# A change to a kernel

A Trainium2 kernel in raw Bass. Each change is traced through the code before it is run; then its result is given, and at the end why.

## The inputs

The reference program's inputs, by name, type and shape:

~~~text
x: float32 [100000, 128]
src: int32 [25000]
dst: int32 [25000]
edge_attr_50: float32 [25000, 50]
edge_weight: float32 [25000]
L0_gnn_W_n2m: float32 [128, 64]
L0_gnn_W_edge: float32 [50, 64]
L0_gnn_W_q: float32 [64, 64]
L0_gnn_b_q: float32 [64]
L0_gnn_W_k: float32 [64, 64]
L0_gnn_b_k: float32 [64]
L0_gnn_W_v: float32 [64, 64]
L0_gnn_b_v: float32 [64]
L0_gnn_W_e: float32 [64, 64]
L0_gnn_W_skip: float32 [64, 64]
L0_gnn_b_skip: float32 [64]
L0_gnn_W_beta: float32 [192, 1]
L0_gnn_W_m2n: float32 [64, 128]
L1_gnn_w1: float32 [128, 128]
L1_gnn_w2: float32 [128, 128]
L1_gnn_b: float32 [128]
~~~

## The kernel

This version passes the check below. Parts that the changes do not touch are left out, as marked.

~~~python
from contextlib import ExitStack
import concourse.bass as bass
from concourse import mybir
F32 = mybir.dt.float32
BF16 = mybir.dt.bfloat16
I32 = mybir.dt.int32
ALU = mybir.AluOpType
ACT = mybir.ActivationFunctionType
AX_X = mybir.AxisListType.X
P = 128
D = 128
DM = 64
R = 50
# ... lines 14 to 17 left out
U = 4
# ... lines 19 to 24 left out
def wait(eng, sem, value):
    if not (isinstance(value, int) and value <= 0):
        eng.wait_ge(sem, value)
def live(k, lag, n):
    return not isinstance(k, int) or 0 <= k - lag < n
def back(k, u, it, lag):
    return k - lag, (u - lag) % U, it + (u - lag) // U
def uses(n, slot):
    return -(-(n - slot) // U)
def run_steps(eng, n, lag, step):
    first, whole = max(1, -(-lag // U)), (n - 1) // U
    for k in range(first * U):
        step(k, k % U, k // U)
    with eng.Fori(first, whole) as it:
        for u in range(U):
# ... lines 40 to 46 stand in the diff
    T = -(-E // (P * U)) * U
    EP = P * T
    G = -(-N // (GN * U)) * U
    assert G == T and G * GN - N < GN and EP - E < T
    VLAST = T - (EP - E)
    T2 = T // 2
    T4 = T // NJ
    G1 = T2 // 2
    GC = G1 + 8
    UV = 12
    h_tab = nc.dram_tensor("h_tab", (N, D), F32, kind="Internal").ap()
    h_two = nc.dram_tensor("h_two", (GC * GN, D), F32, kind="Internal").ap()
    hd_scr = nc.dram_tensor("hd_scr", (T2, P, 2 * D), F32, kind="Internal").ap()
# ... lines 60 to 65 stand in the diff
    with ExitStack() as ctx:
        def sb(name, shape, dt=F32):
            return ctx.enter_context(nc.sbuf_tensor(name, shape, dt))
        def sem(name):
            return ctx.enter_context(nc.semaphore(name))
        pt = ctx.enter_context(nc.psum_tensor("pt", [P, 2, 512], F32))
# ... lines 72 to 79 stand in the diff
        scan_buf = sb("scan_buf", [P, H * (4 * T + 1)])
        def scan_part(first, n):
            return scan_buf[:, H * first:H * (first + n)].rearrange("p (h t) -> p h t", h=H)
        rmax = scan_part(0, T + 1)
# ... lines 84 to 90 left out
        ones_t = sb("ones_t", [P, T])
        ew_t = sb("ew_t", [P, T])
        gidx = sb("gidx", [P, T, 2], I32)
        sidx = sb("sidx", [P, T], I32)
# ... lines 95 to 105 stand in the diff
        xg = sb("xg", [P, U, GN])
        alpha_row = alpha[:, :, :].rearrange("p h t -> p (h t)")
        hd2 = [alpha_row[:, 2 * D * i:2 * D * (i + 1)] for i in range(3)]             + [ring_b[:, 2:4, :].rearrange("p a f -> p (a f)")]
        stats_b = sb("stats_b", [P, U, 2, 3])
# ... lines 110 to 132 left out
        ident = sb("ident", [P, P])
        a_kv = sb("a_kv", [P, 2 * DM])
        a_q = sb("a_q", [P, DM])
        b_kvq = sb("b_kvq", [P, 3 * DM])
# ... lines 137 to 141 left out
        w1_sb = sb("w1_sb", [P, D])
        w2_sb = sb("w2_sb", [P, D])
        bias_x2 = bias3[:, 0:D + 1].rearrange("p (a n) -> p a n", a=1).to_broadcast([P, 2, D + 1])
        bias_z4 = bias3[:, 2 * D + 1:3 * D + 1].rearrange("p (a n) -> p a n", a=1).to_broadcast([P, NJ, D])
        n2mT = hpre[0:DM, 0, 0:D]
        kvq_w = hpre[0:DM, 0, D:D + 3 * DM]
        e_w = hpre[0:DM, 0, 320:384]
        skip_w = hpre[0:DM, 0, 384:448]
        edgeT = hpre[0:DM, 0, 448:448 + R]
        m2n_w = hpre[0:DM, 1, 0:D]
        beta_w = hpre[0:DM, 1, 128:131]
        bskip = hpre[0:DM, 1, 132:133]
        wnsT = hpre[0:DM, 1, 136:264]
        brow = hout_own[0:1, 0, 0:3 * D + 1]
# ... lines 156 to 158 left out
        d_int = [val[:, 1, c, :].bitcast(I32) for c in range(3)]
        s_int = val[:, 1, 3, :].bitcast(I32)
# ... lines 161 to 163 left out
        pad_i = val[0:1, 1, 9, 0:P].bitcast(I32)
        zrows = big[0:EP - E, 0:R]
        dst_all = big[:, 0:EP]
        CH = EP // 8
# ... lines 168 to 172 left out
        drop = val[:, 1, 10, :]
        drop_p = val[:, 1, 11, 0:1]
        drop_row = val[0:1, 1, 12, 0:P]
        drop_i = val[0:1, 1, 13, 0:1].bitcast(I32)
        one_dst, one_src, one_ew = (q_sb[:, 0, i:i + 1] for i in range(3))
        sum_a = hpre[:, 0, 0:D]
        sum_b = hpre[:, 0, D:2 * D]
        keepT = hpre[:, 0, 2 * D:3 * D]
        cumT = hpre[:, 1, 0:P + 1]
# ... lines 182 to 191 stand in the diff
            "lv_b1", "rs_b1", "h_b1", "na_b1",
            "h_cp", "agg_b2", "run_b2", "t_d2", "hT_d2", "mm_d2", "u_d2", "bn_d2", "lv_d2", "rs_d2", "out_d2", "na_d2",
            "ag_c", "t_c", "tc_c", "mm_c", "u_c", "bn_c", "lv_c", "rs_c", "z_c")}
        ring = {n: [sem(f"{n}{u}") for u in range(U)] for n in (
            "xs_in", "xd_in", "ea_in", "xg_in", "xgT_in", "h_st",
            "hd_st", "h_sc", "hs_in", "hg_in", "z_st", "hd_in", "z_sc")}
        last = T // U * 16
        n0 = N - GN
        def node0(g):
            return n0 if isinstance(g, int) and g == G - 1 else g * GN
        def rows_of(tab, g):
            b = node0(g)
            if isinstance(b, int):
                return tab[b:b + GN, :].rearrange("(p j) f -> p (j f)", j=NJ)
            return tab[bass.ds(b, GN), :].rearrange("(p j) f -> p (j f)", j=NJ)
        def store_group(eng, tab, st, j, ju):
            if isinstance(j, int) and j == G - 1:
                for q in range(U):
                    eng.wait_ge(ring[st][q], last - (16 if q == ju else 0))
            eng.dma_start(rows_of(tab, j), hout[ju]).then_inc(ring[st][ju], 16)
# ... lines 212 to 220 left out
        def h_uses(g):
            return 16 * (g // U + 1) if g < G1 else 16 * ((g - G1) // UV + 1)
        def bank_of(g):
            return (g - G1 + 1) % 2 if g >= G1 else 0
# ... lines 225 to 256 stand in the diff
            for i in range(3):
# ... lines 258 to 281 stand in the diff
                if U <= g < G1:
                    sp.wait_ge(S["u_d2"], g - U + 1)
                elif g >= G1 + UV:
                    sp.wait_ge(S["u_d2"], g - UV + 1)
                if g == G1:
                    sp.wait_ge(S["os_b1"], T2)
                if g == GC:
                    for q in range(U):
                        sp.wait_ge(ring["h_sc"][q], 32 * uses(T2, q))
                sp.dma_start(h_rows(g), rows_of(h_two if g < GC else h_tab, g)).then_inc(h_sem(g), 16)
            for g in range(GC):
                sp.dma_start(rows_of(h_two, g), rows_of(h_tab, g)).then_inc(S["h_cp"], 16)
            sp.wait_ge(S["h_cp"], 16 * GC)
            sp.wait_ge(S["mm_d1"], G)
            sp.wait_ge(S["pre_d1"], G)
# ... lines 297 to 308 left out
            for q in range(U):
                sp.wait_ge(ring["hd_st"][q], 16 * uses(T2, q))
# ... lines 311 to 321 left out
        def _(gp):
            gp.memset(ident[:, :], 0.0).then_inc(S["id0"], 1)
            gp.wait_ge(S["id0"], 1)
            gp.affine_select(out=ident[:, :], in_=ident[:, :], compare_op=ALU.not_equal, fill=1.0, base=0,
                             pattern=[[-1, P]], channel_multiplier=1).then_inc(S["id1"], 1)
# ... lines 327 to 332 stand in the diff
                gp.memset(ea_in[:, 0, :], 0.0).then_inc(S["g_one"], 1)
                gp.wait_ge(S["g_one"], 1)
                gp.wait_ge(S["ranked"], 1)
                top_edge, top_place = gp.to_reg(E - 1), gp.to_reg(E)
                def send(t, last_row, seen):
                    col = lambda a: a[:, bass.ds(t, 1)]
                    gp.dma_start(ea_in[0:P - 1, 0, :], ea[0:(P - 1) * T, :].rearrange("(p t) r -> p t r", t=T)
                                 [:, bass.ds(t, 1), :].rearrange("p a r -> p (a r)")).then_inc(S["g_ea"], 16)
                    if last_row:
                        gp.dma_start(ea_in[P - 1:P, 0, :], ea[bass.ds(t + (P - 1) * T, 1), :]).then_inc(S["g_ea"], 16)
                    gp.tensor_copy(idx2[:, 0, 0:1], col(rank_i)).then_inc(S["g_one"], 1)
                    gp.tensor_copy(idx2[:, 0, 1:2], col(rank1_i)).then_inc(S["g_one"], 1)
                    gp.tensor_copy(one_dst.bitcast(I32), col(d_int[0])).then_inc(S["g_one"], 1)
                    gp.tensor_copy(one_src.bitcast(I32), col(s_int)).then_inc(S["g_one"], 1)
                    gp.tensor_copy(one_ew, col(ew_t)).then_inc(S["g_one"], 1)
                    gp.wait_ge(S["g_one"], 1 + 5 * (t + 1))
                    gp.wait_ge(S["g_ea"], seen + (32 if last_row else 16))
                    gp.sem_inc(S["issued"], 1)
                    for tab, one, i, top in ((src_tab[:, :], one_src.bitcast(I32), 0, top_edge),
                                             (ew_tab[:, :], one_ew, 0, top_edge),
                                             (ea_s[:, :], ea_in[:, 0, :], 0, top_edge),
                                             (dst_tab[:, :], one_dst.bitcast(I32), 1, top_place)):
                        gp.indirect_dma_start(out=tab, in_=one, in_offset=None, bounds_check=top, oob_is_err=False,
                                              out_offset=bass.IndirectOffsetOnAxis(ap=idx2[:, 0, i:i + 1], axis=0))\
                            .then_inc(S["g_out"], 16)
                    gp.wait_ge(S["g_out"], 64 * (t + 1))
                with gp.Fori(0, VLAST) as t:
                    send(t, True, 32 * t)
                with gp.Fori(VLAST, T) as t:
                    send(t, False, 16 * t + 16 * VLAST)
                gp.dma_start(s_int[0:P - 1, :], src_s[0:1, 0:(P - 1) * T].rearrange("a (p t) -> (a p) t", t=T))\
                    .then_inc(S["g_back"], 16)
                gp.dma_start(s_int[P - 1:P, 0:VLAST], src_s[0:1, (P - 1) * T:E]).then_inc(S["g_back"], 16)
                gp.dma_start(ew_t[0:P - 1, :], ew_s[0:1, 0:(P - 1) * T].rearrange("a (p t) -> (a p) t", t=T))\
                    .then_inc(S["g_back"], 16)
                gp.dma_start(ew_t[P - 1:P, 0:VLAST], ew_s[0:1, (P - 1) * T:E]).then_inc(S["g_back"], 16)
# ... lines 369 to 393 stand in the diff
                             ALU.mult).then_inc(S["sc_pool"], 1)
            for q in range(U):
                gp.wait_ge(ring["h_st"][q], last)
            gp.wait_ge(S["h_cp"], 16 * GC)
            for k in range(T2):
# ... lines 399 to 401 left out
                for i in range(2):
                    gp.indirect_dma_start(out=h_tab[:, :],
                                          out_offset=bass.IndirectOffsetOnAxis(ap=sidx[:, 2 * k + i:2 * k + i + 1], axis=0),
                                          in_=hd2[u][:, i * D:(i + 1) * D], in_offset=None, bounds_check=top_row,
                                          oob_is_err=False).then_inc(ring["h_sc"][u], 16)
            for q in range(U):
                gp.wait_ge(ring["h_sc"][q], 32 * uses(T2, q))
            gp.wait_ge(S["t_a"], T)
            gp.wait_ge(S["mm_b1"], T2)
            for k in range(T + 3):
                if k < T:
# ... lines 413 to 415 left out
                    gp.indirect_dma_start(out=ring_a[:, u, :], out_offset=None, in_=h_tab[:, :],
                                          in_offset=bass.IndirectOffsetOnAxis(ap=gidx[:, k, 0:1], axis=0))\
# ... lines 418 to 426 left out
            for k in range(T):
# ... lines 428 to 430 left out
                gp.indirect_dma_start(out=out[:, :],
                                      out_offset=bass.IndirectOffsetOnAxis(ap=sidx[:, k:k + 1], axis=0),
                                      in_=hout[q % U][:, i * D:(i + 1) * D], in_offset=None, bounds_check=top_row,
                                      oob_is_err=False).then_inc(ring["z_sc"][q % U], 16)
        @block.tensor
        def _(pe):
            pe.wait_ge(S["w_in"], 16 * 16)
            pe.matmul(pk[:, 0, 0:3 * DM], n2mT, kvq_w, start=True, stop=True).then_inc(S["wprod"], 1)
            pe.matmul(pk[0:R, 1, 0:DM], edgeT, e_w, start=True, stop=True).then_inc(S["wprod"], 1)
            pe.matmul(pt[0:DM, 0, 0:P], skip_w, n2mT, start=True, stop=True).then_inc(S["wprod"], 1)
            pe.wait_ge(S["wcopy"], 2)
            pe.matmul(pt[:, 1, 0:D + 1], wnsT, r_c[:, :], start=True, stop=True).then_inc(S["wprod"], 1)
            pe.matmul(pd[0:1, 0, 0, 0:D + 1], bskip, r_c[:, :], start=True, stop=True).then_inc(S["wprod"], 1)
# ... lines 444 to 469 stand in the diff
                        for j in (2 * b, 2 * b + 1):
# ... lines 471 to 477 stand in the diff
            pe.wait_ge(S["sc"], 2)
            pe.transpose(pt[:, 1, 0:H], cumT[0:H, 0:P], ident[0:H, 0:H]).then_inc(S["sc_pe"], 1)
            pe.wait_ge(S["sc"], 4)
            pe.transpose(pt[0:DM + H, 0, 0:P], sum_a[:, 0:DM + H], ident[:, :])
            pe.transpose(pt[0:DM + H, 0, P:2 * P], sum_b[:, 0:DM + H], ident[:, :]).then_inc(S["sc_pe"], 1)
            pe.wait_ge(S["sc"], 5)
            pe.transpose(pt[:, 1, 0:DM + H], cumT[0:DM + H, 0:P], ident[0:DM + H, 0:DM + H]).then_inc(S["sc_pe"], 1)
            pe.wait_ge(S["sc"], 6)
            def b1_turn(k):
# ... lines 487 to 489 left out
                pe.transpose(pt[:, 1, 0:P], o3[:, k % 2, :], ident[:, :]).then_inc(S["t_b1"], 1)
# ... lines 491 to 500 left out
            def d2_turn(g):
                pe.wait_ge(h_sem(g), h_uses(g))
                if g == G1:
                    pe.wait_ge(S["oT_b1"], T2)
# ... lines 505 to 537 left out
            pe.transpose(pt[:, 0, P:2 * P], sum_b, ident[:, :]).then_inc(S["sc_pe"], 1)
            pe.wait_ge(S["sc"], 8)
            pe.transpose(pt[:, 1, 0:D], cumT[:, 0:P], ident[:, :]).then_inc(S["sc_pe"], 1)
            for k in range(T4 + 1):
# ... lines 542 to 552 left out
                if k > 0:
# ... lines 554 to 559 left out
                    for i in range(NJ):
                        o = pk[:, j % 2, i * D:(i + 1) * D]
                        pe.matmul(o, xgT[:, j % 2, i * P:(i + 1) * P], w1_sb[:, :], start=False, stop=False)
                        mm = pe.matmul(o, xgT[:, 2 + j % 2, i * P:(i + 1) * P], w2_sb[:, :], start=False,
                                       stop=i == NJ - 1)
                    mm.then_inc(S["mm_c"], 1)
        def inv_std(act, spread, per, log_v, r, mv_sem, lv_sem, rs_sem, j):
            wait(act, mv_sem, j + 1)
            act.activation(log_v, spread, ACT.Ln, bias=eps_c[:, 0:1], scale=per).then_inc(lv_sem, 1)
            wait(act, lv_sem, j + 1)
            act.activation(r, log_v, ACT.Exp, scale=-0.5).then_inc(rs_sem, 1)
        def exp_minus(act, e, logit, cl_sem, em_sem, j):
            act.activation(e, logit, ACT.Relu, bias=top_c[:, 0:1]).then_inc(cl_sem, 1)
            wait(act, cl_sem, j + 1)
            act.activation(e, e, ACT.Exp, bias=top_c[:, 0:1], scale=-1.0).then_inc(em_sem, 1)
        eps_c = sb("eps_c", [P, 1])
# ... lines 576 to 581 stand in the diff
            act.activation(a_q[:, :], pk[:, 0, 2 * DM:3 * DM], ACT.Copy)
            act.wait_ge(S["wprod"], 2)
            act.activation(b_kvq[0:R, 0:DM], pk[0:R, 1, 0:DM], ACT.Copy)
            act.activation(b_kvq[0:R, DM:2 * DM], pk[0:R, 1, 0:DM], ACT.Copy)
            act.wait_ge(S["wprod"], 3)
            act.activation(wnsT, pt[0:DM, 0, 0:P], ACT.Copy).then_inc(S["wcopy"], 1)
            act.wait_ge(S["wprod"], 4)
            act.activation(w_sx[:, 0:D + 1], pt[:, 1, 0:D + 1], ACT.Copy).then_inc(S["wcopy"], 1)
            act.wait_ge(S["id1"], 1)
            act.activation(w_sx[:, D + 1:2 * D + 1], ident[:, :], ACT.Copy).then_inc(S["wcopy"], 1)
            def scale_rows(ju, n, first=0):
                for i in range(first, n):
# ... lines 594 to 599 stand in the diff
                    wait(act, S["kv_a"], j + 1)
                    wait(act, S["pr_a"], j - 1)
                    kv = pk[:, ju % 2, DM:2 * DM].rearrange("p (h c) -> p h c", h=H)
                    vo = val[:, :, :, j] if isinstance(j, int) else \
                        val[:, :, :, bass.ds(j, 1)].rearrange("p h c a -> p h (c a)")
                    act.activation(vo, kv, ACT.Copy).then_inc(S["v_a"], 1)
# ... lines 606 to 615 stand in the diff
                    exp_minus(act, em[:, u % 2, :], pd[:, u % 2, :, D], S["cl_d1"], S["em_d1"], k)
                if live(k, 3, T):
                    g, gu, itg = back(k, u, it, 3)
                    wait(act, S["nb_d1"], g + 1)
                    wait(act, ring["h_st"][gu], 16 * itg)
                    scale_rows(gu, NJ - 1)
                if live(k, 1, T):
                    wait(act, S["bn_d1"], j + 1)
                    act.activation(lv[:, ju, :, :], stats[:, ju, :, :, 2], ACT.Ln, bias=eps_c[:, 0:1], scale=1.0 / D)\
                        .then_inc(S["lv_d1"], 1)
                if live(k, 3, T):
                    scale_rows(gu, NJ, NJ - 1).then_inc(S["na_d1"], 1)
# ... lines 628 to 634 stand in the diff
            def b1_evict(k):
                act.wait_ge(S["t_b1"], k + 1)
                if k > 1:
                    act.wait_ge(S["mm_b1"], k - 1)
                act.activation(ring_b[:, k % 2, :], pt[:, 1, 0:P], ACT.Copy).then_inc(S["oT_b1"], 1)
            def b1_gate(j):
# ... lines 641 to 644 left out
                act.activation(pair[:, j % 2, :].rearrange("p (i f) -> p i f", i=2),
                               pd_bank[:, j % 2, :, D + 1:2 * D + 1], ACT.Copy).then_inc(S["xb_b1"], 1)
# ... lines 647 to 656 left out
            def d2_evict(g):
# ... lines 658 to 660 left out
                act.activation(xgT[:, g % 2, :], pt[:, bank_of(g), :], ACT.Copy).then_inc(S["hT_d2"], 1)
# ... lines 662 to 701 left out
            for k in range(T4 + 3):
                if k < T4:
# ... lines 704 to 707 left out
                    act.activation(xgT[:, u, :], pd_bank[:, u, 0, :], ACT.Copy)
                    act.activation(xgT[:, 2 + u, :], pd_bank[:, u, 1, :], ACT.Copy).then_inc(S["tc_c"], 1)
# ... lines 710 to 714 left out
        def _(dve):
            chain = [0]
            s_ch = sem("chain")
            def link(ins):
# ... lines 719 to 744 stand in the diff
            link(dve.tensor_tensor(brow_r, brow, brow_b[0:1, 0, :], ALU.subtract))
# ... lines 746 to 757 stand in the diff
                dve.wait_ge(S["g_iota"], 2)
                dve.tensor_copy(dst_all, dst_all.bitcast(I32)).then_inc(S["g_rank"], 1)
                dve.tensor_copy(jrow, jrow.bitcast(I32)).then_inc(S["g_rank"], 1)
                dve.tensor_copy(eidx, eidx.bitcast(I32)).then_inc(S["g_rank"], 1)
                dve.tensor_copy(d_f[0], d_int[0]).then_inc(S["g_rank"], 1)
                dve.memset(rank, 0.0).then_inc(S["g_rank"], 1)
                done = 5
                dve.wait_ge(S["g_rank"], done)
                for c in range(EP // CH):
                    some = dst_all[:, c * CH:(c + 1) * CH]
                    with dve.Fori(0, T) as t:
                        own, me = d_f[0][:, bass.ds(t, 1)], eidx[:, bass.ds(t, 1)]
                        dve.tensor_scalar(hits, jrow, me, None, ALU.is_lt).then_inc(S["g_rank"], 1)
                        dve.wait_ge(S["g_rank"], t * 4 + (done + 1))
                        dve.scalar_tensor_tensor(out=hits, in0=some, scalar=own, in1=hits, op0=ALU.is_equal,
                                                 op1=ALU.mult).then_inc(S["g_rank"], 1)
                        dve.wait_ge(S["g_rank"], t * 4 + (done + 2))
                        dve.scalar_tensor_tensor(out=hits, in0=some, scalar=own, in1=hits, op0=ALU.is_lt,
                                                 op1=ALU.add).then_inc(S["g_rank"], 1)
                        dve.wait_ge(S["g_rank"], t * 4 + (done + 3))
                        dve.reduce_sum(part[:, bass.ds(t, 1)], hits, AX_X).then_inc(S["g_rank"], 1)
                        dve.wait_ge(S["g_rank"], t * 4 + (done + 4))
                    done += 4 * T
                    dve.tensor_tensor(rank, rank, part, ALU.add).then_inc(S["g_rank"], 1)
                    dve.tensor_scalar(eidx, eidx, -float(CH), None, ALU.add).then_inc(S["g_rank"], 1)
                    done += 2
                    dve.wait_ge(S["g_rank"], done)
                dve.tensor_copy(rank_i, rank).then_inc(S["g_rank"], 1)
                dve.wait_ge(S["g_rank"], done + 1)
                dve.tensor_scalar(rank1_i, rank, 1.0, None, ALU.add).then_inc(S["ranked"], 1)
# ... lines 788 to 801 left out
            dve.tensor_copy(em[:, 0, 0:1], ones_t[:, 0:1]).then_inc(S["wcopy"], 1)
# ... lines 803 to 815 left out
            def step_a(k, u, it):
                if live(k, 1, T):
                    j, ju, _ = back(k, u, it, 1)
                    wait(dve, S["q_a"], j + 1)
                    dve.scalar_tensor_tensor(out=prod[:, ju % 2, :], in0=pk[:, ju % 2, 0:DM], scalar=QSCALE,
                                             in1=q_sb[:, ju % 2, :], op0=ALU.mult, op1=ALU.mult).then_inc(S["pr_a"], 1)
                if live(k, 0, T):
                    wait(dve, S["em_d1"], k + 1)
                    dve.tensor_scalar(ep[:, u % 2, :], em[:, u % 2, :], 1.0, None, ALU.add).then_inc(S["ep_d1"], 1)
                if live(k, 1, T):
                    wait(dve, S["pr_a"], j + 1)
                    ao = alpha[:, :, j:j + 1] if isinstance(j, int) else alpha[:, :, bass.ds(j, 1)]
                    dve.reduce_sum(ao, prod[:, ju % 2, :].rearrange("p (h c) -> p h c", h=H), AX_X)\
                        .then_inc(S["al_a"], 1)
                if live(k, 0, T):
                    wait(dve, S["ep_d1"], k + 1)
                    dve.reciprocal(beta[:, u % 2, :], ep[:, u % 2, :]).then_inc(S["be_d1"], 1)
                if live(k, 0, T):
                    wait(dve, ring["xg_in"][u], 16 * (it + 1))
                    wait(dve, S["na_d1"], k - U + 1)
                    wait(dve, S["be_d1"], k + 1)
                    for i in range(NJ):
                        ins = dve.scalar_tensor_tensor(
                            out=hpre[:, u, i * D:(i + 1) * D], in0=pd[:, u % 2, i, 0:D],
                            scalar=beta[:, u % 2, i:i + 1], in1=xg[:, u, i * D:(i + 1) * D],
                            op0=ALU.mult, op1=ALU.add)
                    ins.then_inc(S["pre_d1"], 1)
                if live(k, 2, T):
                    g, gu, _ = back(k, u, it, 2)
                    wait(dve, S["rs_d1"], g + 1)
                    neg_mean(gu, NJ // 2).then_inc(S["nb_d1"], 1)
                if live(k, 0, T):
                    wait(dve, S["pre_d1"], k + 1)
                    pair_stats(u, NJ // 2).then_inc(S["bn_d1"], 1)
# ... lines 850 to 868 left out
            for h in range(H):
                ins = dve.scalar_tensor_tensor(out=rmax[:, h, 1:T + 1], in0=pfar[:, :], scalar=carm[:, h:h + 1],
# ... lines 871 to 883 left out
            for h in range(H - 1):
                vh = val[:, h, :, :]
                ins = dve.tensor_tensor(vh, vh, alpha[:, h, :].rearrange("p (a t) -> p a t", a=1)
# ... lines 887 to 906 left out
            for h in range(H):
                ins = dve.scalar_tensor_tensor(out=rden[:, h, :], in0=cdec[:, h, :], scalar=carn[:, DM + h:DM + h + 1],
# ... lines 909 to 911 left out
            for h in range(H):
                for c in range(C):
                    ins = dve.scalar_tensor_tensor(out=val[:, h, c, :], in0=cdec[:, h, :],
# ... lines 915 to 917 left out
            for h in range(H):
                vh = val[:, h, :, :]
                ins = dve.tensor_tensor(vh, vh, rden[:, h, :].rearrange("p (a t) -> p a t", a=1)
# ... lines 921 to 929 left out
            def b1_mix(j):
# ... lines 931 to 940 left out
                for i in range(2):
                    ins = dve.scalar_tensor_tensor(out=hpre_b[:, ju, i * D:(i + 1) * D], in0=pd_bank[:, j % 2, i, 0:D],
# ... lines 943 to 976 left out
            def d2_rows(g):
                gu = g % U
# ... lines 979 to 1028 left out
            for k in range(T4 + 3):
                if k < T4:
                    for i in range(NJ):
                        t = NJ * k + i
                        ins = dve.scalar_tensor_tensor(out=agg[:, t, :], in0=carg, scalar=psame[:, t:t + 1],
# ... lines 1034 to 1055 left out
def kernel(**inputs):
    import numpy as _np
    import concourse.bacc as _bacc
    from concourse import mybir as _mybir
    from concourse.bass_utils import run_bass_kernel_spmd as _run
    a = {k: _np.ascontiguousarray(v) for k, v in inputs.items()}
    x = a["x"]
    n = x.shape[0]
# ... lines 1064 to 1072 stand in the diff
        "b_skip": a["L0_gnn_b_skip"].reshape(-1, 1),
        "w_beta": _np.ascontiguousarray(a["L0_gnn_W_beta"].reshape(3, DM).T), "w_m2n": a["L0_gnn_W_m2n"],
        "w_1": a["L1_gnn_w1"], "w_2": a["L1_gnn_w2"], "b_1": row(a["L1_gnn_b"]),
    }
    nc = _bacc.Bacc("TRN2", target_bir_lowering=False, num_devices=1)
    args = {k: nc.dram_tensor(f"in_{k}", v.shape, _mybir.dt.from_np(v.dtype), kind="ExternalInput").ap()
            for k, v in arrays.items()}
    out = nc.dram_tensor("out_z", _OUT[0], _mybir.dt.from_np(_np.dtype(_OUT[1])), kind="ExternalOutput").ap()
    gnn_kernel(nc, out=out, **args)
    r = _run(nc, [{f"in_{k}": v for k, v in arrays.items()}], core_ids=[0])
    return r.results[0]["out_z"]
~~~

## The check

Each version is built for the chip and then run in the instruction-level simulator with its race detector on. The run must end, and the outputs must be finite and agree with the reference within bounds. A version can fail by a data race, a semaphore race, a deadlock, NaN or inf, wrong values, a read of memory that it has not written, or a refusal by the build. The simulator fills memory that was never written with NaN and refuses most reads of bytes that still belong to an earlier tile.

## Change 1, to the kernel above

~~~diff
--- before.py
+++ after.py
@@ -40,7 +40,7 @@
             step(it * U + u, u, it)
     for k in range(whole * U, n + lag):
         step(k, k % U, k // U)
-def gnn_kernel(nc, x, xT, src, dst, ea, ew, w_n2mT, w_edgeT, w_q, b_q, w_k, b_k, w_v, b_v,
+def gnn_kernel(nc, x, xT, src, dst, ea, eaT, ew, w_n2mT, w_edgeT, w_q, b_q, w_k, b_k, w_v, b_v,
                w_e, w_skip, b_skip, w_beta, w_m2n, w_1, w_2, b_1, out):
     N = x.shape[0]
     E = src.shape[1]
@@ -60,6 +60,7 @@
     dst_tab = nc.dram_tensor("dst_s", (EP + 2, 1), I32, kind="Internal").ap()
     ea_s = nc.dram_tensor("ea_s", (EP, R), F32, kind="Internal").ap()
     ea_t = ea_s.rearrange("(p t) r -> p t r", p=P)
+    eaT_s = nc.dram_tensor("eaT_s", (T2, R, 2 * P), F32, kind="Internal").ap()
     src_tab = nc.dram_tensor("src_s", (E, 1), I32, kind="Internal").ap()
     ew_tab = nc.dram_tensor("ew_s", (E, 1), F32, kind="Internal").ap()
     dst_s, src_s, ew_s = (tab.rearrange("n a -> a n") for tab in (dst_tab, src_tab, ew_tab))
@@ -72,8 +73,9 @@
         pk = ctx.enter_context(nc.psum_tensor("pk", [P, 2, 512], F32))
         pd = ctx.enter_context(nc.psum_tensor("pd", [P, 2, NJ, 256], F32))
         pd_bank = pd[:, :, :, :].rearrange("p s (b j) n -> p s b (j n)", b=2)
-        big = sb("big", [P, D * T])
-        xdT_all = big[:, :].rearrange("p (t n) -> p t n", t=T)
+        big = sb("big", [P, D * (T + 1)])
+        xT_two = big[:, :].rearrange("p (t n) -> p t n", t=T + 1)
+        xdT_all = xT_two[:, 0:T, :]
         agg = xdT_all
         val = sb("val", [P, H, C, T])
         alpha = sb("alpha", [P, H, T])
@@ -95,11 +97,8 @@
         ring_a = sb("ring_a", [P, U, D])
         ring_b = sb("ring_b", [P, U, D])
         pair = sb("pair", [P, 2, 2 * D])
-        ring_d = pair[:, :, 0:D]
         carg = pair[:, 0, 0:D]
-        ring_c = pair[:, :, D:2 * D]
-        ring_e = sb("ring_e", [P, 2, D])
-        ea_in = sb("ea_in", [P, U, R])
+        ea_in = sb("ea_in", [P, 1, R])
         q_sb = sb("q_sb", [P, 2, DM])
         prod = sb("prod", [P, 2, DM])
         o3 = sb("o3", [P, 2, 2 * DM])
@@ -182,10 +181,10 @@
         carm = sb("carm", [P, H])
         carn = sb("carn", [P, DM + H])
         S = {n: sem(n) for n in (
-            "w_in", "pad_in", "edge_in", "edge_in2", "padded", "id0", "id1", "fills", "gp_fill", "wprod", "wcopy",
+            "w_in", "fill_e", "pad_in", "ea_cp", "z_cp", "edge_in", "edge_in2", "padded", "id0", "id1", "fills", "gp_fill", "wprod", "wcopy",
             "rows", "r_o", "rows_in", "dsteps", "issued", "drops", "drop_in", "checked", "ordered",
-            "g_all", "g_iota", "g_rank", "ranked", "g_one", "g_ea", "g_out", "g_back",
-            "mv_a", "t_a", "xsT_a", "kv_a", "q_a", "v_a", "pr_a", "al_a",
+            "g_all", "g_iota", "g_rank", "ranked", "g_one", "g_ea", "g_out", "g_back", "g_turn",
+            "t_a", "xsT_a", "kv_a", "q_a", "v_a", "pr_a", "al_a",
             "mm_d1", "cl_d1", "em_d1", "ep_d1", "be_d1", "pre_d1", "bn_d1", "lv_d1", "rs_d1", "nb_d1", "na_d1",
             "sc", "sc_pe", "sc_act", "sc_pool",
             "os_b1", "t_b1", "oT_b1", "mm_b1", "cl_b1", "em_b1", "xb_b1", "ep_b1", "be_b1", "pre_b1", "bn_b1",
@@ -225,32 +224,21 @@
         block = ctx.enter_context(nc.Block())
         @block.sync
         def _(sp):
-            loads = [(n2mT, w_n2mT), (kvq_w[:, 0:DM], w_k), (kvq_w[:, DM:2 * DM], w_v),
-                     (kvq_w[:, 2 * DM:3 * DM], w_q), (e_w, w_e), (skip_w, w_skip), (edgeT, w_edgeT),
-                     (m2n_w, w_m2n), (beta_w, w_beta), (bskip, b_skip), (w1_sb[:, :], w_1), (w2_sb[:, :], w_2),
-                     (b_kvq[R:R + 1, 0:DM], b_k), (b_kvq[R:R + 1, DM:2 * DM], b_v),
-                     (b_kvq[R:R + 1, 2 * DM:3 * DM], b_q)]
-            sp.wait_ge(S["fills"], 1)
-            for to, of in loads:
-                sp.dma_start(to, of).then_inc(S["w_in"], 16)
-            sp.dma_start(brow[0:1, 2 * D + 1:3 * D + 1], b_1).then_inc(S["w_in"], 16)
             sp.wait_ge(S["padded"], 1)
             sp.dma_start(dst_s[0:1, 0:1], pad_i[0:1, P - 1:P]).then_inc(S["pad_in"], 16)
             sp.dma_start(dst_s[0:1, 1:E + 1], dst).then_inc(S["pad_in"], 16)
             sp.dma_start(dst_s[0:1, E + 1:EP + 2], pad_i[0:1, 0:EP + 1 - E]).then_inc(S["pad_in"], 16)
-            sp.dma_start(ea_s[0:E, :], ea).then_inc(S["pad_in"], 16)
-            sp.dma_start(ea_s[E:EP, :], zrows).then_inc(S["pad_in"], 16)
-            sp.wait_ge(S["fills"], 2)
+            sp.wait_ge(S["fill_e"], 1)
             sp.dma_start(s_int[0:P - 1, :], src[0:1, 0:(P - 1) * T].rearrange("a (p t) -> (a p) t", t=T))\
                 .then_inc(S["edge_in"], 16)
             sp.dma_start(s_int[P - 1:P, 0:VLAST], src[0:1, (P - 1) * T:E]).then_inc(S["edge_in"], 16)
+            sp.wait_ge(S["pad_in"], 3 * 16)
+            for i, shift in enumerate((1, 0, 2)):
+                sp.dma_start(d_int[i], dst_s[0:1, shift:shift + EP].rearrange("a (p t) -> (a p) t", t=T))\
+                    .then_inc(S["edge_in"], 16)
             sp.dma_start(ew_t[0:P - 1, :], ew[0:1, 0:(P - 1) * T].rearrange("a (p t) -> (a p) t", t=T))\
                 .then_inc(S["edge_in"], 16)
             sp.dma_start(ew_t[P - 1:P, 0:VLAST], ew[0:1, (P - 1) * T:E]).then_inc(S["edge_in"], 16)
-            sp.wait_ge(S["pad_in"], 5 * 16)
-            for i, shift in enumerate((1, 0, 2)):
-                sp.dma_start(d_int[i], dst_s[0:1, shift:shift + EP].rearrange("a (p t) -> (a p) t", t=T))\
-                    .then_inc(S["edge_in"], 16)
             sp.wait_ge(S["drops"], 1)
             sp.dma_start(drop_row, drop_p).then_inc(S["drop_in"], 16)
             sp.wait_ge(S["rows"], 1)
@@ -258,24 +246,22 @@
                 sp.dma_start(bias3[i:i + 1, :], brow_b[0:1, i, :]).then_inc(S["rows_in"], 16)
             sp.wait_ge(S["r_o"], 1)
             sp.dma_start(r_o[DM:P, 1, :], r_o[0:DM, 0, :]).then_inc(S["rows_in"], 16)
+            sp.wait_ge(S["ea_cp"], 16)
             sp.wait_ge(S["ordered"], 1)
             def step_a(k, u, it):
                 if live(k, 0, T):
-                    wait(sp, S["t_a"], k - U + 1)
-                    sp.dma_start(ea_in[:, u, :], ea_t[:, k, :] if isinstance(k, int)
-                                 else ea_t[:, bass.ds(k, 1), :].rearrange("p a r -> p (a r)"))\
-                        .then_inc(ring["ea_in"][u], 16)
+                    if u % 2 == 0:
+                        wait(sp, S["kv_a"], k - 2)
+                        sp.dma_start(pair[0:R, u // 2, :], eaT_s[k // 2, :, :] if isinstance(k, int)
+                                     else eaT_s[bass.ds(it * 2 + u // 2, 1), :, :].rearrange("a r n -> (a r) n"))\
+                            .then_inc(ring["ea_in"][u // 2], 16)
                     wait(sp, S["pre_d1"], k - U + 1)
                     sp.dma_start(xg[:, u, :], rows_of(x, k)).then_inc(ring["xg_in"][u], 16)
                     wait(sp, S["mm_d1"], k - U + 1)
                     sp.dma_start(xgT[:, u, :], xT[k, :, :] if isinstance(k, int)
                                  else xT[bass.ds(k, 1), :, :].rearrange("a p n -> (a p) n"))\
                         .then_inc(ring["xgT_in"][u], 16)
-                if live(k, 5, T):
-                    j, ju, _ = back(k, u, it, 5)
-                    wait(sp, S["na_d1"], j + 1)
-                    store_group(sp, h_tab, "h_st", j, ju)
-            run_steps(sp, T, 5, step_a)
+            run_steps(sp, T, 0, step_a)
             for q in range(U):
                 sp.wait_ge(ring["h_st"][q], last)
             def load_h(g):
@@ -327,6 +313,8 @@
             gp.wait_ge(S["checked"], 1)
             unsorted = gp.value_load(drop_i, min_val=0, max_val=1)
             with gp.If(unsorted > 0):
+                gp.wait_ge(S["z_cp"], 16)
+                gp.wait_ge(S["ea_cp"], 16)
                 gp.dma_start(dst_all.bitcast(I32), dst_s[0:1, 1:EP + 1].to_broadcast([P, EP])).then_inc(S["g_all"], 16)
                 gp.iota(jrow.bitcast(I32), [[1, CH]], base=0, channel_multiplier=0).then_inc(S["g_iota"], 1)
                 gp.iota(eidx.bitcast(I32), [[1, T]], base=0, channel_multiplier=T).then_inc(S["g_iota"], 1)
@@ -369,25 +357,28 @@
                 for i, shift in enumerate((1, 0, 2)):
                     gp.dma_start(d_int[i], dst_s[0:1, shift:shift + EP].rearrange("a (p t) -> (a p) t", t=T))\
                         .then_inc(S["g_back"], 16)
+                with gp.Fori(0, T2) as q:
+                    for i in range(2):
+                        gp.dma_start(ea_in[:, 0, :], ea_t[:, bass.ds(q * 2 + i, 1), :].rearrange("p a r -> p (a r)"))\
+                            .then_inc(S["g_turn"], 16)
+                        gp.wait_ge(S["g_turn"], q * 64 + (32 * i + 16))
+                        gp.dma_start(eaT_s[bass.ds(q, 1), :, i * P:(i + 1) * P].rearrange("a r p -> p (a r)"),
+                                     ea_in[:, 0, :], allow_slow_non_contiguous=True).then_inc(S["g_turn"], 16)
+                        gp.wait_ge(S["g_turn"], q * 64 + (32 * i + 32))
                 gp.wait_ge(S["g_back"], 7 * 16)
             gp.sem_inc(S["ordered"], 1)
             gp.wait_ge(S["dsteps"], 1)
             top_row = gp.to_reg(N - 1)
-            for k in range(T + 3):
-                j = k - 3
-                if j >= 0:
-                    gp.wait_ge(S["xsT_a"], j + 1)
-                    gp.tensor_copy(xdT_all[:, j, :], ring_c[:, j % 2, :]).then_inc(S["mv_a"], 1)
-                if k < T:
-                    u = k % U
-                    if k >= U:
-                        gp.wait_ge(S["t_a"], k - U + 1)
-                    gp.indirect_dma_start(out=ring_a[:, u, :], out_offset=None, in_=x[:, :],
-                                          in_offset=bass.IndirectOffsetOnAxis(ap=gidx[:, k, 0:1], axis=0))\
-                        .then_inc(ring["xs_in"][u], 16)
-                    gp.indirect_dma_start(out=ring_b[:, u, :], out_offset=None, in_=x[:, :],
-                                          in_offset=bass.IndirectOffsetOnAxis(ap=gidx[:, k, 1:2], axis=0))\
-                        .then_inc(ring["xd_in"][u], 16)
+            for k in range(T):
+                u = k % U
+                if k >= U:
+                    gp.wait_ge(S["t_a"], k - U + 1)
+                gp.indirect_dma_start(out=ring_a[:, u, :], out_offset=None, in_=x[:, :],
+                                      in_offset=bass.IndirectOffsetOnAxis(ap=gidx[:, k, 0:1], axis=0))\
+                    .then_inc(ring["xs_in"][u], 16)
+                gp.indirect_dma_start(out=ring_b[:, u, :], out_offset=None, in_=x[:, :],
+                                      in_offset=bass.IndirectOffsetOnAxis(ap=gidx[:, k, 1:2], axis=0))\
+                    .then_inc(ring["xd_in"][u], 16)
             gp.wait_ge(S["sc_act"], 2)
             vh = val[:, H - 1, :, :]
             gp.tensor_tensor(vh, vh, alpha[:, H - 1, :].rearrange("p (a t) -> p a t", a=1).to_broadcast([P, C, T]),
@@ -444,26 +435,30 @@
             pe.wait_ge(S["wcopy"], 5)
             pe.wait_ge(S["rows_in"], 4 * 16)
             pe.wait_ge(S["id1"], 1)
-            def step_a(k, u, it):
-                if live(k, 1, T):
-                    j, ju, _ = back(k, u, it, 1)
-                    wait(pe, S["xsT_a"], j + 1)
-                    wait(pe, S["v_a"], j - 1)
-                    wait(pe, S["pr_a"], j - 1)
-                    pe.matmul(pk[:, ju % 2, 0:3 * DM], ring_e[:, ju % 2, :], b_kvq[:, :], start=True, stop=False)
-                    pe.matmul(pk[:, ju % 2, 0:2 * DM], ring_d[:, ju % 2, :], a_kv[:, :], start=False, stop=False)
-                    pe.matmul(pk[:, ju % 2, 2 * DM:3 * DM], ring_c[:, ju % 2, :], a_q[:, :], start=False, stop=True)\
+            for k in range(T + 1):
+                if k > 0:
+                    j = k - 1
+                    pe.wait_ge(S["xsT_a"], j + 1)
+                    pe.wait_ge(ring["ea_in"][j // 2 % 2], 16 * (j // 4 + 1))
+                    if j > 1:
+                        pe.wait_ge(S["v_a"], j - 1)
+                        pe.wait_ge(S["pr_a"], j - 1)
+                    pe.matmul(pk[:, j % 2, 0:3 * DM], pair[:, j // 2 % 2, j % 2 * P:(j % 2 + 1) * P], b_kvq[:, :],
+                              start=True, stop=False)
+                    pe.matmul(pk[:, j % 2, 0:2 * DM], xT_two[:, j + 1, :], a_kv[:, :], start=False, stop=False)
+                    pe.matmul(pk[:, j % 2, 2 * DM:3 * DM], xT_two[:, j, :], a_q[:, :], start=False, stop=True)\
                         .then_inc(S["kv_a"], 1)
-                if live(k, 0, T):
-                    wait(pe, ring["xs_in"][u], 16 * (it + 1))
-                    wait(pe, ring["xd_in"][u], 16 * (it + 1))
-                    wait(pe, ring["ea_in"][u], 16 * (it + 1))
-                    wait(pe, S["xsT_a"], k - 1)
-                    pe.transpose(pt[:, u % 2, 0:P], ring_a[:, u, :], ident[:, :])
-                    pe.transpose(pt[:, u % 2, P:2 * P], ring_b[:, u, :], ident[:, :])
-                    pe.transpose(pt[0:R, u % 2, 2 * P:3 * P], ea_in[:, u, :], ident[:, :]).then_inc(S["t_a"], 1)
-                    wait(pe, ring["xgT_in"][u], 16 * (it + 1))
-                    wait(pe, S["pre_d1"], k - 1)
+                if k < T:
+                    u = k % U
+                    pe.wait_ge(ring["xs_in"][u], 16 * (k // U + 1))
+                    pe.wait_ge(ring["xd_in"][u], 16 * (k // U + 1))
+                    if k > 1:
+                        pe.wait_ge(S["xsT_a"], k - 1)
+                    pe.transpose(pt[:, u % 2, 0:P], ring_b[:, u, :], ident[:, :])
+                    pe.transpose(pt[:, u % 2, P:2 * P], ring_a[:, u, :], ident[:, :]).then_inc(S["t_a"], 1)
+                    pe.wait_ge(ring["xgT_in"][u], 16 * (k // U + 1))
+                    if k > 1:
+                        pe.wait_ge(S["pre_d1"], k - 1)
                     for b in range(2):
                         pe.matmul(pd[:, u % 2, 2 * b:2 * b + 2, 0:D + 1], ones3[:, :], bias_x2,
                                   start=True, stop=False)
@@ -471,7 +466,6 @@
                             mm = pe.matmul(pd[:, u % 2, j, 0:D + 1], xgT[:, u, j * P:(j + 1) * P], w_sx[:, 0:D + 1],
                                            start=False, stop=j % 2 == 1)
                     mm.then_inc(S["mm_d1"], 1)
-            run_steps(pe, T, 1, step_a)
             pe.wait_ge(S["sc"], 1)
             pe.transpose(pt[0:H, 0, 0:P], sum_a[:, 0:H], ident[:, :])
             pe.transpose(pt[0:H, 0, P:2 * P], sum_b[:, 0:H], ident[:, :]).then_inc(S["sc_pe"], 1)
@@ -576,6 +570,18 @@
         top_c = sb("top_c", [P, 1])
         @block.scalar
         def _(act):
+            loads = [(n2mT, w_n2mT), (kvq_w[:, 0:DM], w_k), (kvq_w[:, DM:2 * DM], w_v),
+                     (kvq_w[:, 2 * DM:3 * DM], w_q), (e_w, w_e), (skip_w, w_skip), (edgeT, w_edgeT),
+                     (m2n_w, w_m2n), (beta_w, w_beta), (bskip, b_skip),
+                     (b_kvq[R:R + 1, 0:DM], b_k), (b_kvq[R:R + 1, DM:2 * DM], b_v),
+                     (b_kvq[R:R + 1, 2 * DM:3 * DM], b_q), (brow[0:1, 2 * D + 1:3 * D + 1], b_1),
+                     (w1_sb[:, :], w_1), (w2_sb[:, :], w_2)]
+            act.wait_ge(S["fills"], 1)
+            for to, of in loads:
+                act.dma_start(to, of).then_inc(S["w_in"], 16)
+            act.dma_start(ea_s[E:EP, :], zrows).then_inc(S["z_cp"], 16)
+            act.dma_start(eaT_s[:, :, :].rearrange("q r n -> (q r) n"), eaT[:, :, :].rearrange("q r n -> (q r) n"))\
+                .then_inc(S["ea_cp"], 16)
             act.preload_act_table_set("natural_log_exp_and_others")
             act.wait_ge(S["wprod"], 1)
             act.activation(a_kv[:, :], pk[:, 0, 0:2 * DM], ACT.Copy)
@@ -594,6 +600,7 @@
                     ins = act.activation(hout[ju][:, i * D:(i + 1) * D], hpre[:, ju, i * D:(i + 1) * D],
                                          ACT.Identity, bias=nb_of(ju, i), scale=rs_of(ju, i))
                 return ins
+            act.wait_ge(S["z_cp"], 16)
             def step_a(k, u, it):
                 if live(k, 1, T):
                     j, ju, _ = back(k, u, it, 1)
@@ -606,10 +613,9 @@
                     act.activation(q_sb[:, ju % 2, :], pk[:, ju % 2, 2 * DM:3 * DM], ACT.Copy).then_inc(S["q_a"], 1)
                 if live(k, 0, T):
                     wait(act, S["t_a"], k + 1)
-                    wait(act, S["kv_a"], k - 1)
-                    wait(act, S["mv_a"], k - 1)
-                    act.activation(pair[:, u % 2, :], pt[:, u % 2, 0:2 * P], ACT.Copy)
-                    act.activation(ring_e[0:R, u % 2, :], pt[0:R, u % 2, 2 * P:3 * P], ACT.Copy)\
+                    wait(act, S["kv_a"], k)
+                    act.activation((xT_two[:, k:k + 2, :] if isinstance(k, int) else xT_two[:, bass.ds(k, 2), :])
+                                   .rearrange("p a n -> p (a n)"), pt[:, u % 2, 0:2 * P], ACT.Copy)\
                         .then_inc(S["xsT_a"], 1)
                     wait(act, S["mm_d1"], k + 1)
                     wait(act, S["pre_d1"], k - 1)
@@ -628,7 +634,11 @@
                 if live(k, 1, T):
                     wait(act, S["lv_d1"], j + 1)
                     act.activation(rs[:, ju, :, :], lv[:, ju, :, :], ACT.Exp, scale=-0.5).then_inc(S["rs_d1"], 1)
-            run_steps(act, T, 3, step_a)
+                if live(k, 4, T):
+                    g, gu, _ = back(k, u, it, 4)
+                    wait(act, S["na_d1"], g + 1)
+                    store_group(act, h_tab, "h_st", g, gu)
+            run_steps(act, T, 4, step_a)
             act.wait_ge(S["sc"], 3)
             act.activation(decay[:, :, :], decay[:, :, :], ACT.Exp).then_inc(S["sc_act"], 1)
             act.activation(alpha[:, :, :], alpha[:, :, :], ACT.Exp).then_inc(S["sc_act"], 1)
@@ -719,26 +729,32 @@
                 chain[0] += 1
                 ins.then_inc(s_ch, 1)
                 dve.wait_ge(s_ch, chain[0])
-            dve.memset(b_kvq[:, :], 0.0)
+            dve.memset(pad_i[0:1, 0:P - 1], N)
+            dve.memset(pad_i[0:1, P - 1:P], -1).then_inc(S["padded"], 1)
+            dve.memset(brow, 0.0)
+            dve.memset(zrows, 0.0)
+            dve.memset(b_kvq[:, :], 0.0).then_inc(S["fills"], 1)
+            dve.memset(s_int, 0)
+            dve.memset(ew_t[:, :], 0.0).then_inc(S["fill_e"], 1)
             dve.memset(bias3[:, :], 0.0)
-            dve.memset(brow, 0.0).then_inc(S["fills"], 1)
-            dve.memset(pad_i[0:1, 0:P - 1], N)
-            dve.memset(pad_i[0:1, P - 1:P], -1)
-            dve.memset(zrows, 0.0).then_inc(S["padded"], 1)
-            dve.memset(s_int, 0)
-            dve.memset(ew_t[:, :], 0.0).then_inc(S["fills"], 1)
             dve.memset(eps_c[:, :], EPS)
             dve.memset(top_c[:, :], TOP)
             dve.memset(r_o[:, :, :], 0.0)
-            dve.memset(ring_e[:, :, :], 1.0)
+            dve.memset(pair[:, :, :], 1.0)
             dve.memset(ones3[:, :], 1.0)
             link(dve.memset(ones_t[:, :], 1.0))
+            dve.wait_ge(S["edge_in"], 7 * 16)
+            link(dve.tensor_tensor(drop, d_int[0], d_int[1], ALU.is_lt))
+            dve.reduce_max(drop_p, drop, AX_X).then_inc(S["drops"], 1)
             dve.wait_ge(S["w_in"], 16 * 16)
             dve.tensor_copy(r_c[:, 0:D], m2n_w)
             dve.tensor_copy(r_o[0:DM, 0, D + 1:2 * D + 1], m2n_w)
             dve.tensor_scalar(r_o[0:DM, 0, 0:D], m2n_w, -1.0, None, ALU.mult)
             dve.tensor_tensor(r_o[0:DM, 0, D:D + 1], beta_w[:, 0:1], beta_w[:, 2:3], ALU.add).then_inc(S["r_o"], 1)
             dve.tensor_tensor(r_c[:, D:D + 1], beta_w[:, 1:2], beta_w[:, 2:3], ALU.subtract).then_inc(S["wcopy"], 1)
+            dve.wait_ge(S["drop_in"], 16)
+            dve.reduce_max(drop_i, drop_row, AX_X).then_inc(S["checked"], 1)
+            dve.wait_ge(S["checked"], 1)
             dve.wait_ge(S["wprod"], 5)
             link(dve.tensor_copy(brow[0:1, 0:D + 1], pd[0:1, 0, 0, 0:D + 1]))
             link(dve.tensor_copy(brow_b[0:1, 0, :], brow))
@@ -746,12 +762,6 @@
             link(dve.tensor_copy(brow_b[0:1, 1, :], brow_r))
             link(dve.tensor_tensor(brow, brow_r, brow_b[0:1, 1, :], ALU.subtract))
             dve.tensor_copy(brow_b[0:1, 2, :], brow).then_inc(S["rows"], 1)
-            dve.wait_ge(S["edge_in"], 7 * 16)
-            link(dve.tensor_tensor(drop, d_int[0], d_int[1], ALU.is_lt))
-            dve.reduce_max(drop_p, drop, AX_X).then_inc(S["drops"], 1)
-            dve.wait_ge(S["drop_in"], 16)
-            dve.reduce_max(drop_i, drop_row, AX_X).then_inc(S["checked"], 1)
-            dve.wait_ge(S["checked"], 1)
             unsorted = dve.value_load(drop_i, min_val=0, max_val=1)
             with dve.If(unsorted > 0):
                 dve.wait_ge(S["g_all"], 16)
@@ -1064,9 +1074,14 @@
     whole = n // GN
     groups = _np.concatenate([x[:whole * GN], x[n - GN:]]).reshape(whole + 1, P, NJ, D)
     row = lambda v: v.reshape(1, -1)
+    ea = a["edge_attr_50"]
+    t = -(-len(ea) // (P * U)) * U
+    eaT = _np.zeros((P * t, R), ea.dtype)
+    eaT[:len(ea)] = ea
+    eaT = _np.ascontiguousarray(eaT.reshape(P, t // 2, 2, R).transpose(1, 3, 2, 0).reshape(t // 2, R, 2 * P))
     arrays = {
         "x": x, "xT": _np.ascontiguousarray(groups.transpose(0, 3, 2, 1).reshape(whole + 1, D, GN)),
-        "src": row(a["src"]), "dst": row(a["dst"]), "ea": a["edge_attr_50"], "ew": row(a["edge_weight"]),
+        "src": row(a["src"]), "dst": row(a["dst"]), "ea": a["edge_attr_50"], "eaT": eaT, "ew": row(a["edge_weight"]),
         "w_n2mT": _np.ascontiguousarray(a["L0_gnn_W_n2m"].T), "w_edgeT": _np.ascontiguousarray(a["L0_gnn_W_edge"].T),
         "w_q": a["L0_gnn_W_q"], "b_q": row(a["L0_gnn_b_q"]), "w_k": a["L0_gnn_W_k"], "b_k": row(a["L0_gnn_b_k"]),
         "w_v": a["L0_gnn_W_v"], "b_v": row(a["L0_gnn_b_v"]), "w_e": a["L0_gnn_W_e"], "w_skip": a["L0_gnn_W_skip"],
~~~

### Trace

1. The hunks in order.
 - Signature: adds `eaT`.
 - DRAM: adds `eaT_s` (T2, R, 2P).
 - SBUF: `big` grows to D*(T+1) and gains `xT_two`. `ring_c`, `ring_d` and `ring_e` go. `ea_in` shrinks to one slot.
 - Semaphores: `fill_e`, `ea_cp`, `z_cp`, `g_turn` in; `mv_a` out.
 - sync: weight loads leave, edge loads are reordered, `step_a` loads `pair` from `eaT_s`, and the h stores leave.
 - gpsimd: two waits and a transposing loop in the unsorted branch. The gather loop loses its copy.
 - tensor: unrolled loop, two transposes, new matmul operands.
 - scalar: weight loads, `z_cp`/`ea_cp` DMAs, one copy of 256 columns, stores at lag 4.
 - vector: memset order, and the drop check moved earlier.
 - Host: builds `eaT`.

2. Space. `big` gains 512 B per partition, `ring_e` gives back 1024 B and `ea_in` gives back 600 B. The total shrinks.

3. Host layout. `reshape(P, t // 2, 2, R).transpose(1, 3, 2, 0)` puts ea[p*t + 2q + i, r] at [q, r, i*P + p]. PE reads `pair[:, j // 2 % 2, j % 2 * P:...]`, so j = 2q+i gives column block i and edge p*T + j. This matches `ea_t`. The kernel's T is `-(-E // (P * U)) * U`, the same number, and padding is zero.

4. Who fills `pair`? `memset(pair, 1.0)` gives row 50 the bias factor 1. Rows 51 to 127 are 1 against rows of `b_kvq` that are memset to 0. The DMA writes rows 0:50. Is the memset ordered before that DMA? It precedes `link(...ones_t)`, a completed wait on the FIFO vector engine. Then come `drops`, `checked`, gpsimd's `ordered`, and sync's wait on it. Closed.

5. Ring `ea_in`. Sync at k=0 uses slot 0, k=2 slot 1, k=4 slot 0 with `kv_a >= 2`. The slot's last readers were j=0 and j=1, which make kv_a = 2. In the loop, it=1 and u=2 give k=6: index 2+1=3=k//2, wait 4, readers 2 and 3. PE waits 16*(j//4+1): j=4 needs 32 on semaphore 0, after loads k=0 and 4. For j=T-1 it needs 16*T/4 on semaphore 1, which has T/4 loads. The wait before each refill keeps at most one load per slot in flight.

6. `xT_two`. The transpose of `ring_b` (dst) lands at 0:P and that of `ring_a` (src) at P:2P. The copy at k writes dst to slot k and src to slot k+1. Matmul j reads slot j+1 with `a_kv` and slot j with `a_q`, as the old `ring_d`/`ring_c` pairing did. Does copy k destroy the src of k-1 in slot k too soon? `wait(act, S["kv_a"], k)` means matmuls 0..k-1 are complete: k=1 needs 1, k=T-1 needs T-1. At the end slots 0..T-1 hold dst, so `xdT_all` is right, and slot T is the extra one allocated.

7. Can that stronger wait cycle? PE at iteration k issues matmul k-1 first, needing `xsT_a >= k` (scalar step k-1), `v_a >= k-2` (scalar step k-2) and `pr_a >= k-2` (vector step k-2). It then issues transposes k. Scalar step k already waits `kv_a >= k` for its V copy. Dependencies point backward only. The reuse of pt bank k%2 waits `xsT_a >= k-1`, covering copy k-2. The pk bank is guarded by v_a and pr_a, and pr_a follows q_a.

8. Stores on scalar. Lag 4: at k=4 group 0 is stored after `na_d1 >= 1`. `run_steps` with lag 4 starts its loop at it=1, where `back` gives it-1 and slot u, so g>=0. `scale_rows` at step k handles g=k-3. For g=4 (step 7) it waits `h_st[0] >= 16`, and store 0 was issued at step 4. The last trip, k=T+3, stores T-1: other slots need `last`, its own needs last-16, all issued. Sync and gpsimd still wait `last` on all four. The scalar steps that feed PE never depend on a store not yet issued.

9. Weight loads. The list counts 10 + 3 + brow + w1 + w2 = 16, so `16 * 16` stands. `fills` is now raised by the `b_kvq` memset, after the memsets of `brow` and `zrows` on the same in-order engine. The `bias3` memset comes after it, but the bias rows are written only after `rows`. The scalar copies write `b_kvq` rows 0:R and the DMAs write row R, so they are disjoint.

10. Edge loads. `padded` follows both pad memsets. `pad_in` has three DMAs, wait 48. `fill_e` follows `s_int` and `ew_t`. `edge_in` receives 2+3+2 = 7 increments of 16, against 7*16.

11. Moved drop check. Sync, after `drops`, sends `drop_row` before it waits on `rows`. Vector waits `drop_in`, raises `checked`, then produces `rows`. PE's fifth wprod needs the `wcopy` from `r_c`, which vector issues before waiting for `drop_in`. No cycle. `drop_i` is not touched between `checked` and `value_load`.

12. `zrows` lies in `big`. Its DMA ends with `z_cp`; scalar waits for it before `step_a` writes `xT_two`, and gpsimd before `dst_all` is loaded. The `ea_s` tail write is covered by the same wait. `ea_s[0:E]` loses its plain load: who writes it before the new read? It is read only in the unsorted branch, after the scatters there are waited through `g_out`.

13. Transposing loop. For q, i: load, wait 64q+32i+16, store, wait 64q+32i+32. Values are 16, 32, 48, 64, then 80, so there is no gap. The store target [q, r, i*P+p] is the host layout. The earlier full copy into `eaT_s` is finished by `ea_cp`. Each store has 128*50 = 6400 single elements. The Trainium skill warns that too many descriptors on the Pool queue overflow its 16 KiB-per-partition carveout. At 16 B each over 16 partitions that holds 16384 descriptors, so 6400 fit. `ordered` follows all these waits, and sync waits `ea_cp` as well in the sorted case.

14. Removed copy. `mv_a` had its scalar wait and gpsimd increment removed together. Gathers still wait `t_a` before ring reuse, and `t_a` comes from the later transpose, of `ring_a`. TensorE completes in order, so the `ring_b` read is covered too. Later B1 writes to `pair` by scalar follow kv_a = T, after every PE read of it.

15. Weighing. No certain or possible fault was found. The riskiest new access is the overlapping write `xT_two[:, k:k+2]`, closed by `wait(act, S["kv_a"], k)`. Next is the element-wise store into `eaT_s`, closed by `g_turn` and `ea_cp`. Some risk remains in how the build takes the dynamic two-slot slice and the strided store. The forecast is a pass.

Verdict before the run: it passes the check (chance of passing: 84 in 100).

### Result

The version passed the check. It also gave the right result on a Trainium2 chip.

## Why change 1 passed

A near version failed with a data race:

~~~text
RaceCondition: Single-core race (core 0)
WRITE(big) without proper synchronization with prior op READ(big) that updates ea_cp to 32, but this WRITE only waited on ea_cp >= 0. The prior op is SDMA packets on HWDGE queue of Activation (qActDynamicHW) engines 0,1,2,3,4,5,6,7,8,9,10 (#17 on engine 0).
Prior Instruction I-13114 : ACT DMACopy out=[dt.float32@ea_s_set+1250000:[[50, 88], [1, 50]]] in=[dt.float32@big_set:[[25216, 88], [1, 50]]] queue=qActDynamicHW mode=Copy oob_is_err=True cce_op=AluOpType.bypass single_packet=False ant_dge_precooked=True  update:S[ea_cp]+=16
[cut]
~~~

From that version to this one:

~~~diff
--- before.py
+++ after.py
@@ -182,5 +182,5 @@
         carn = sb("carn", [P, DM + H])
         S = {n: sem(n) for n in (
-            "w_in", "fill_e", "pad_in", "ea_cp", "edge_in", "edge_in2", "padded", "id0", "id1", "fills", "gp_fill", "wprod", "wcopy",
+            "w_in", "fill_e", "pad_in", "ea_cp", "z_cp", "edge_in", "edge_in2", "padded", "id0", "id1", "fills", "gp_fill", "wprod", "wcopy",
             "rows", "r_o", "rows_in", "dsteps", "issued", "drops", "drop_in", "checked", "ordered",
             "g_all", "g_iota", "g_rank", "ranked", "g_one", "g_ea", "g_out", "g_back", "g_turn",
@@ -247,5 +247,5 @@
             sp.wait_ge(S["r_o"], 1)
             sp.dma_start(r_o[DM:P, 1, :], r_o[0:DM, 0, :]).then_inc(S["rows_in"], 16)
-            sp.wait_ge(S["ea_cp"], 2 * 16)
+            sp.wait_ge(S["ea_cp"], 16)
             sp.wait_ge(S["ordered"], 1)
             def step_a(k, u, it):
@@ -314,5 +314,6 @@
             unsorted = gp.value_load(drop_i, min_val=0, max_val=1)
             with gp.If(unsorted > 0):
-                gp.wait_ge(S["ea_cp"], 2 * 16)
+                gp.wait_ge(S["z_cp"], 16)
+                gp.wait_ge(S["ea_cp"], 16)
                 gp.dma_start(dst_all.bitcast(I32), dst_s[0:1, 1:EP + 1].to_broadcast([P, EP])).then_inc(S["g_all"], 16)
                 gp.iota(jrow.bitcast(I32), [[1, CH]], base=0, channel_multiplier=0).then_inc(S["g_iota"], 1)
@@ -579,7 +580,7 @@
             for to, of in loads:
                 act.dma_start(to, of).then_inc(S["w_in"], 16)
+            act.dma_start(ea_s[E:EP, :], zrows).then_inc(S["z_cp"], 16)
             act.dma_start(eaT_s[:, :, :].rearrange("q r n -> (q r) n"), eaT[:, :, :].rearrange("q r n -> (q r) n"))\
                 .then_inc(S["ea_cp"], 16)
-            act.dma_start(ea_s[E:EP, :], zrows).then_inc(S["ea_cp"], 16)
             act.preload_act_table_set("natural_log_exp_and_others")
             act.wait_ge(S["wprod"], 1)
@@ -600,4 +601,5 @@
                                          ACT.Identity, bias=nb_of(ju, i), scale=rs_of(ju, i))
                 return ins
+            act.wait_ge(S["z_cp"], 16)
             def step_a(k, u, it):
                 if live(k, 1, T):
~~~

The easiest place to break is `big`. `zrows = big[0:EP - E, 0:R]` is the source of a DMA to `ea_s[E:EP, :]`, and scalar's first copy into `xT_two` writes the same bytes.

The near version put that DMA on `ea_cp`, and scalar never waited for it. Only sync and the unsorted branch of gpsimd waited for 32. With sorted input gpsimd skips that wait, gathers, and lets PE transpose. `t_a` is raised before PE's wait on `ring["xgT_in"]`, so sync's wait does not hold back the first copy.

The message names the read: 88 rows of 50 from `big`, updating `ea_cp` to 32, against a WRITE that "only waited on ea_cp >= 0". The writer is not named; it is likely scalar's copy into `xT_two`.

This version moves the read to `z_cp`. Scalar runs `act.wait_ge(S["z_cp"], 16)` before `step_a`, and gpsimd waits for it before loading `dst_all`. The separate semaphore also spares scalar a wait for the large `eaT_s` copy.

The deciding rule is the Trainium skill's on DMA: issuing does not mean the source has been read, and only the full increment shows the transfer is done. The message applies it to a DMA started from scalar's own queue.

Within the loop, `wait(act, S["kv_a"], k)` keeps slot k until matmul k-1 has read its src columns.

The trace in hindsight. The forecast was right. Step 12 decided it: it saw that `zrows` lies in `big` and named both waits on `z_cp`, the one before scalar's `step_a` and the one before `dst_all`. Step 13's carveout capacity of 16384 descriptors was an estimate from the skill's sizes, not a printed limit. The passing build settles step 15's doubt about the dynamic two-slot slice and the strided store. Whether the simulator or chip input took the unsorted branch is not shown, so that loop counts as not run. Step 15 called the overlapping `xT_two` write the riskiest; the near run shows that the DMA read of `big` deserved equal weight.

To carry over. When a DMA that reads a scratch view of a buffer moves to another queue, find the first later write to those bytes on each branch and check that its engine waits, directly or through a chain, for that DMA's full increment. Starting the DMA from the writer's own engine gives no such order when the write is a compute instruction, like scalar's copy here.
